# A change to a kernel

A Trainium2 kernel in Tile for eight cores. Each change is traced through the code before it is run; then its result is given, and at the end why.

## The inputs

From the reference program:

~~~python
kernel_name = 'mk_adj_preln_d4_adj_r2_753952'
~~~

The reference program's inputs, by name, type and shape, before any split over the cores:

~~~text
x: bfloat16 [1354, 256]
adj: bfloat16 [1354, 1354]
L0_gnn_Wq: bfloat16 [256, 256]
L0_gnn_bq: bfloat16 [256]
L0_gnn_Wk: bfloat16 [256, 256]
L0_gnn_bk: bfloat16 [256]
L0_gnn_Wv: bfloat16 [256, 256]
L0_gnn_bv: bfloat16 [256]
L1_gnn_W_sa: bfloat16 [256, 256]
L1_gnn_a_sa: bfloat16 [1, 512]
L1_gnn_W_gcnb: bfloat16 [256, 256]
L1_gnn_b_gcnb: bfloat16 [256]
L1_gnn_Wa: bfloat16 [1, 512]
L1_gnn_ba: bfloat16 [1]
L1_gnn_Wb: bfloat16 [1, 512]
L1_gnn_bb: bfloat16 [1]
L2_gnn_W: bfloat16 [256, 256]
L2_gnn_b: bfloat16 [256]
L3_gnn_W: bfloat16 [256, 256]
L3_gnn_U: bfloat16 [256, 256]
~~~

## The kernel

This version passes the check below. Parts that the changes do not touch are left out, as marked.

~~~python
import numpy as np
import ml_dtypes
import concourse.bass as bass
from concourse import mybir
BF = mybir.dt.bfloat16
F32 = mybir.dt.float32
AF = mybir.ActivationFunctionType
OP = mybir.AluOpType
AX = mybir.AxisListType
N, D, NC = 1354, 256, 8
Q = 170
NT = (96, 74)
WT = (96, 80)
NCH = (6, 5)
C0 = (0, 6)
C = 11
BIG = 1.0e30
VW = 258
BANKS = ((0, 3), (3, 3), (6, 3), (9, 2))
TBANKS = (((0, 5), (5, 5), (10, 1)), ((0, 6), (6, 5)))
ALL = [list(range(NC))]
def input_shard_spec():
    return {}
# ... lines 24 to 37 left out
def kernel(tc, ins, outs):
    with tc.manual_schedule():
        _body(tc, ins, outs)
def _body(tc, ins, outs):
# ... lines 42 to 50 left out
    def within(v, lo, hi):
        return nc.s_assert_within(v, lo, hi, skip_runtime_bounds_check_because=why)
# ... lines 53 to 55 left out
    with tc.sbuf_pool(name="sb", bufs=1) as sb, tc.psum_pool(name="ps", bufs=1) as ps:
        def S(shape, dt, name):
            return sb.tile(shape, dt, name=name)
        def bank(name, dt=F32):
            return ps.tile([128, 512 if dt == F32 else 1024], dt, name=name, tag="st", bufs=5)
        def small(name, dt=F32):
            return ps.tile([128, 512 if dt == F32 else 1024], dt, name=name, tag="sm", bufs=3)
        xt = S([96, 2, D], BF, "xt")
# ... lines 64 to 66 left out
        W = {}
        def wtile(nm):
            W[nm] = S([128, 2, D], BF, nm + "_s")
        def loadw(nm, eng):
            if nm not in W:
                wtile(nm)
            eng.dma_start(out=W[nm][:], in_=ins[nm][:, :].rearrange("(k p) f -> p k f", p=128))
        def loadr(nm, n, eng):
            W[nm] = S([1, n], BF, nm + "_s")
            src = ins[nm]
            src = src[:].unsqueeze(0) if len(src.shape) == 1 else src[:, :]
            eng.dma_start(out=W[nm][:], in_=src)
# ... lines 79 to 85 left out
        act.activation(warm_act[:, 0:1], warm_src[0:1, 0:1], AF.Exp)
        def warm(n, cols=512):
            w = small("warm")
            for _ in range(n):
                pe.matmul(w[:, 0:cols], warm_src[:, 0:128], warm_src[:, 0:cols], start=True, stop=True)
        loadw("L0_gnn_Wv", act)
        ident = S([128, 128], BF, "ident")
        onesb = S([128, 176], BF, "onesb")
# ... lines 94 to 100 left out
        ident2 = S([128, 128], BF, "ident2")
# ... lines 102 to 112 left out
        wcol = S([128, 3, 4], BF, "wcol")
# ... lines 114 to 119 left out
        ht = {i: S([128, 2, 176], BF, f"ht{i}") for i in (0, 1, 3)}
        gh = [[S([128, NCH[t], VW if i in (0, 3) else D], BF, f"gh{i}{t}") for t in range(2)] for i in range(4)]
        vn = {i: S([96, 2, D], BF, f"vn{i}") for i in (0, 3)}
        gt0 = [S([128, 2, NC, WT[t]], BF, f"gta{t}") for t in range(2)]
        gt3 = [S([128, 2, NC, WT[t]], BF, f"gtd{t}") for t in range(2)]
        go = [S([NT[t], NC, D], BF, f"go{t}") for t in range(2)]
        vn1 = S([96, 2, VW], BF, "vn1")
        gv1 = [S([128, NCH[t], VW], BF, f"gv1{t}") for t in range(2)]
# ... lines 128 to 141 left out
        with tc.collective(replica_groups=ALL, sems=16, shared_outs=shared) as cc:
            sem = list(cc.sems)
            nsem = [0]
            def send(dst, src, pattern, acquire, **sizes):
                s = sem[nsem[0]]
                nsem[0] += 1
                kw = {"sizes": sizes} if sizes else {}
                inc = cc.remote_dma_broadcast_einops(dst, src, remote_sem=s, repeat=pattern, **kw)
                return (s, inc, acquire)
            def send_all(calls):
                s = sem[nsem[0]]
                total, acquires = 0, []
                for f in calls:
                    i0 = nsem[0]
                    _, inc, acq = f()
                    nsem[0] = i0
                    total += inc
                    acquires += acq
                nsem[0] += 1
                return [(s, total, acquires)]
            def arrive(*tokens):
                for s, inc, acquire in tokens:
                    cc.wait_inc(s, inc, acquire=acquire)
            def send_rows(g, h, t):
                w = WT[t]
                return send(g[t][:, :, 0:D], h[0:w, t, :], "R (a c) f -> S (R a) c f", [g[t][:, :, 0:D]], a=16, c=NCH[t])
            def send_t(g, h, t):
                return send(g[t][:], h[:, :, t * 96:t * 96 + WT[t]], "R p k f -> S p k R f", [g[t][:]])
            def key_t(g, k, c):
                t = 0 if c < 6 else 1
                return g[t][:, k].rearrange("p r f -> p (r f)")[:, c - C0[t]::NCH[t]]
            def key_n(g, c):
                t = 0 if c < 6 else 1
                return g[t][:, c - C0[t]]
            def layernorm(i, src, pre, post, mid=None):
                st, mv, ve, rs, xc = [], [], [], [], []
                for t in range(2):
                    st.append(S([96, 6], F32, f"st{i}{t}"))
                    mv.append(S([96, 2], F32, f"mv{i}{t}"))
                    ve.append(S([96, 1], F32, f"ve{i}{t}"))
                    rs.append(S([96, 1], F32, f"rs{i}{t}"))
                    xc.append(S([96, D], F32, f"xc{i}{t}"))
                def stats(t):
                    dve.bn_stats(st[t][0:NT[t]], src[0:NT[t], t, :])
                def rstd(t):
                    n = NT[t]
                    dve.bn_aggr(mv[t][0:n], st[t][0:n])
                    dve.tensor_scalar(ve[t][0:n], mv[t][0:n, 1:2], 1e-5, None, OP.add)
                    pool.tensor_tensor(rs[t][0:n], ve[t][0:n], mhalf[0:n, 0:1], OP.pow)
                def center(t):
                    n = NT[t]
                    dve.tensor_scalar(xc[t][0:n], src[0:n, t, :], mv[t][0:n, 0:1], 0.0, OP.subtract, OP.max)
                pre(0)
                stats(0)
                rstd(0)
                center(0)
                pre(1)
                stats(1)
                act.mul(hn[i][0:96, 0, :], xc[0][:], rs[0][:])
                send0 = post(0)
                rstd(1)
                if send0:
                    send0()
                center(1)
                if mid:
                    mid(xc)
                dve.tensor_scalar(hn[i][0:74, 1, :], xc[1][0:74], rs[1][0:74], None, OP.mult)
                send1 = post(1)
                if send1:
                    send1()
                return xc, rs
            def transpose_own(i, t, eng):
                n = NT[t]
                pt = small(f"pt{i}{t}", BF)
                v = pt[:, 0:192].rearrange("p (k f) -> p k f", k=2)
                for k in range(2):
                    pe.transpose(v[:, k, 0:n], hn[i][0:n, t, k * 128:k * 128 + 128], ident[0:n, 0:n])
                dst = ht[i][:, :, t * 96:t * 96 + n]
                if eng is act:
                    act.copy(dst, v[:, :, 0:n])
                else:
                    dve.tensor_copy(dst, v[:, :, 0:n])
            def col_of(row_ap, n, p, off):
                for j in range(n):
                    pe.matmul(p[:, off + j:off + j + 1], row_ap[:, j * 128:(j + 1) * 128], onesb[0:1, 0:1],
                              start=True, stop=True, skip_group_check=True)
            def transpose_w(w, dst, tag):
                p = small(tag, BF)
                v = p[:, 0:512].rearrange("p (k f) -> p k f", k=2)
                for dk in range(2):
                    for ek in range(2):
                        pe.transpose(v[:, dk, ek * 128:ek * 128 + 128], w[:, ek, dk * 128:dk * 128 + 128], ident[:])
                act.copy(dst[:], v)
            def matw(lw, rw, dst, scale, tag):
                p = bank(tag)
                v = p[:].rearrange("p (k f) -> p k f", k=2)
                for dk in range(2):
                    for ek in range(2):
                        pe.matmul(v[:, dk, :], lw[:, ek, dk * 128:dk * 128 + 128], rw[:, ek, :],
                                  start=(dk == 0 and ek == 0), stop=(dk == 1 and ek == 1), skip_group_check=True)
                act.mul(dst[:], v, scale)
            def queries(m, hT, t, tag, eng, bias=None):
                n = NT[t]
                p = small(f"{tag}p{t}")
                v = p[:, 0:2 * n].rearrange("p (k f) -> p k f", k=2)
                g = S([128, 2, n], BF, f"{tag}{t}")
                for mk in range(2):
                    for k in range(2):
                        pe.matmul(v[:, mk, :], m[:, k, mk * 128:mk * 128 + 128], hT[:, k, t * 96:t * 96 + n],
                                  start=(mk == 0 and k == 0), stop=(k == 1), skip_group_check=True)
                if bias is None:
                    (act.copy if eng is act else dve.tensor_copy)(g[:], v)
                else:
                    for mk in range(2):
                        if eng is act:
                            act.activation(g[:, mk, :], v[:, mk, :], AF.Identity, bias=bias[:, mk:mk + 1])
                        else:
                            dve.tensor_scalar(g[:, mk, :], v[:, mk, :], bias[:, mk:mk + 1], None, OP.add)
                return g
            def values(i, w, t, eng):
                n = NT[t]
                p = small(f"vp{i}{t}")
                for k in range(2):
                    pe.matmul(p[0:n, 0:D], ht[i][:, k, t * 96:t * 96 + n], w[:, k, :], start=(k == 0), stop=(k == 1))
                (act.copy if eng is act else dve.tensor_copy)(vn[i][0:n, t, :], p[0:n, 0:D])
            Wq, Wk = W["L0_gnn_Wq"], W["L0_gnn_Wk"]
            m0 = S([128, 2, D], BF, "m0")
            matw(Wq, Wk, m0, 1.0 / 16.0, "m0p")
            wvT = S([128, 2, D], BF, "wvT")
            c0 = S([128, 2], F32, "c0")
            e_t0, e_h1, e_h2, e_t3 = [], [], [], []
            adjt = S([128, C, Q], BF, "adjt")
            def adj_blocks(t):
                n = NT[t]
                v = adjn[0:n, t, :].rearrange("p (r f) -> p r f", r=NC)
                dve.tensor_copy(adjb[0][0:n, t], v[:, :, 0:96])
                dve.tensor_copy(adjb[1][0:n, t, :, 0:74], v[:, :, 96:Q])
            adjp = [bank(f"adjp{b}", BF) for b in range(4)]
            def adj_tr(b, t):
                c_, nch = BANKS[b]
                n = NT[t]
                for j in range(nch):
                    kt = 0 if c_ + j < 6 else 1
                    src = adjb[kt][0:n, t].rearrange("p r f -> p (r f)")[:, c_ + j - C0[kt]::NCH[kt]]
                    pe.transpose(adjp[b][:, j * Q + t * 96:j * Q + t * 96 + n], src, ident[0:n, 0:n])
            def adj_evac(b, eng):
                c_, nch = BANKS[b]
                d = adjt[:, c_:c_ + nch, :]
                s = adjp[b][:, 0:nch * Q].rearrange("p (c f) -> p c f", f=Q)
                (act.copy if eng is act else dve.tensor_copy)(d, s)
            c0p = small("c0p")
            def post0(t):
                transpose_own(0, t, act)
                if t == 0:
                    warm(1)
                else:
                    adj_tr(2, 0)
                    adj_tr(3, 0)
                return lambda: e_t0.append(send_t(gt0, ht[0], t))
            def mid0(xc):
                adj_blocks(0)
                adj_tr(0, 0)
                adj_tr(1, 0)
                warm(1, 256)
# ... lines 306 to 312 left out
            adj_blocks(1)
            act.mul(c0[:], c0p[:, 0:2], 1.0 / 16.0)
            adj_tr(0, 1)
            adj_tr(1, 1)
            adj_evac(0, dve)
            adj_evac(1, act)
            g0 = [queries(m0, ht[0], 0, "g0", dve, c0)]
            adj_tr(2, 1)
            adj_tr(3, 1)
            adj_evac(2, dve)
            g0.append(queries(m0, ht[0], 1, "g0", act, c0))
            adj_evac(3, act)
            late = ("L1_gnn_W_gcnb", "L2_gnn_W", "L3_gnn_W", "L3_gnn_U")
            for nm in late:
                wtile(nm)
                pool.memset(W[nm][:, 0, 0:1], 0.0)
            adjc = S([128, 11, 176], BF, "adjc")
            pool.memset(adjc[:, :, 0:6], 0.0)
            pool.memset(adjc[:, :, 170:176], 1.0)
            pool.memset(adjc[:, 10, :], 0.0)
            diagt = S([128, C, Q], BF, "diagt")
            pool.memset(diagt[:, 0, 0:1], 0.0)
            pool.memset(wcol[:, :, 0:1], 0.0)
            for j, nm in enumerate(("L1_gnn_a_sa", "L1_gnn_Wa", "L1_gnn_Wb")):
# ... lines 337 to 355 left out
            pool.memset(srn[:], 0.0)
            def view(tile, t, nch):
                return tile[:, 0:nch * NT[t]].rearrange("p (c f) -> p c f", f=NT[t])
            def open_bank(tag, t, b, lhs, rhs, pads=False):
                c_, nch = TBANKS[t][b]
                n = NT[t]
                st = bank(f"{tag}{t}{b}")
                v = view(st, t, nch)
                pads = pads and c_ + nch > 6
                if pads:
                    pe.matmul(v, ident[:], padc[:, c_:c_ + nch].unsqueeze(2).to_broadcast([128, nch, n]),
                              start=True, stop=False, skip_group_check=True)
                pe.matmul(v, lhs[:], rhs[:, c_:c_ + nch, t * 96:t * 96 + n], start=not pads, stop=False, skip_group_check=True)
                return v
            def softmax(i, s, g, gt_e, between=None, idle=()):
                pm = [S([128, 3, NT[t]], BF, f"pm{i}{t}") for t in range(2)]
                nm = [S([NT[t], 1], BF, f"nm{i}{t}") for t in range(2)]
                et = [S([128, C, NT[t]], BF, f"et{i}{t}") for t in range(2)]
                def dots(t, b, j0=0):
                    c_, nch = TBANKS[t][b]
                    for j in range(j0, nch):
                        for k in range(2):
                            pe.matmul(s[t][b][:, j, :], key_t(gt, k, c_ + j), g[t][:, k, :],
                                      start=False, stop=(j == nch - 1 and k == 1), skip_group_check=True)
                def top(t, b):
                    dve.tensor_reduce(pm[t][:, b, :], s[t][b].rearrange("p c f -> p f c"), AX.X, OP.max)
                def flip(t):
                    p = small(f"mt{i}{t}", BF)
                    for b in range(2):
                        pe.transpose(p[0:NT[t], b * 128:b * 128 + 128], pm[t][:, b, :], ident[:])
                    return p
                def neg(t, p):
                    dve.tensor_reduce(nm[t][:], p[0:NT[t], 0:256], AX.X, OP.max, negate=True)
                def sub(t):
                    n = NT[t]
                    for b, (c_, nch) in enumerate(TBANKS[t]):
                        pe.matmul(s[t][b], nm[t][:].to_broadcast([n, 128]),
                                  ident[0:n, 0:n].unsqueeze(1).to_broadcast([n, nch, n]),
                                  start=False, stop=True, skip_group_check=True)
                    for b, (c_, nch) in enumerate(TBANKS[t]):
                        act.activation(et[t][:, c_:c_ + nch, :], s[t][b], AF.Exp)
                gt, e_t = gt_e
                idle = list(idle) + [None] * 4
                run = lambda f: f() if f else None
                arrive(e_t[0])
                dots(0, 0)
                top(0, 0)
                if between:
                    between[2]()
                    between[0]()
                else:
                    dots(1, 0)
                    top(1, 0)
                arrive(e_t[1])
                dots(0, 2)
                dve.tensor_tensor(pm[0][:, 0, :], s[0][2][:, 0, :], pm[0][:, 0, :], OP.max)
                dots(0, 1)
                top(0, 1)
                if between:
                    between[1]()
                    dots(1, 0)
                    top(1, 0)
                dots(1, 1)
                run(idle[0])
                p0 = flip(0)
                if not between:
                    top(1, 1)
                neg(0, p0)
                if between:
                    top(1, 1)
                run(idle[1])
                if not between:
                    p1 = flip(1)
                    neg(1, p1)
                sub(0)
                if between:
                    p1 = flip(1)
                    neg(1, p1)
                run(idle[2])
                sub(1)
                return et
            def rowsum(tag, et, t):
                p = small(tag)
                for c in range(C):
                    pe.matmul(p[0:NT[t], 0:1], et[:, c, :], onesb[:, 0:1], start=(c == 0), stop=(c == C - 1), skip_group_check=True)
                return p
            def gather(p, g, w, chunks, n, q0=0):
                v = p[:, 0:2 * n].rearrange("p (k f) -> p k f", k=2)
                for c in chunks:
                    for k in range(2):
                        pe.matmul(v[:, k, :], key_n(g, c)[:, k * 128:k * 128 + 128], w[:, c, q0:q0 + n],
                                  start=(c == 0 and k == 0), stop=(c == C - 1), skip_group_check=True)
                return v
            def evac(v, n, name, eng):
                u = S([128, 2, n], BF, name)
                (act.copy if eng is act else dve.tensor_copy)(u[:], v)
                return u
            def attend(p, et, g, t, width):
                n = NT[t]
                for c in range(C):
                    pe.matmul(p[0:n, 0:width], et[t][:, c, :], key_n(g, c)[:, 0:width],
                              start=(c == 0), stop=(c == C - 1), skip_group_check=True)
            def attend_t(tag, p, et, g, den, eng):
                n = NT[1]
                v = gather(small(f"{tag}p"), g, et[1], range(C), n)
                dp = rowsum(f"{tag}d", den[1], 1)
                u = evac(v, n, tag, eng)
                for k in range(2):
                    pe.matmul(p[0:n, k * 128:k * 128 + 128], u[:, k, :], ident[:], start=(k == 0), stop=(k == 1), skip_group_check=True)
                return dp[0:n, 0:1]
            def project(p, u, w, t, start=True):
                n = NT[t]
                for k in range(2):
                    pe.matmul(p[0:n, 0:D], u[:, k, :], w[:, k, :], start=(start and k == 0), stop=(k == 1), skip_group_check=True)
            s0 = [[None] * 3, [None] * 2]
            s0[0][0] = open_bank("s0", 0, 0, ident2, adjt, True)
            def values0():
                values(0, wvT, 0, dve)
                values(0, wvT, 1, act)
                e_h0.extend(send_all([lambda t=t: send_rows(gh[0], vn[0], t) for t in range(2)]))
            def between0():
                s0[0][2] = open_bank("s0", 0, 2, ident2, adjt, True)
                s0[0][1] = open_bank("s0", 0, 1, ident2, adjt, True)
            def between1():
                s0[1][0] = open_bank("s0", 1, 0, ident2, adjt, True)
                s0[1][1] = open_bank("s0", 1, 1, ident2, adjt, True)
            wsT = S([128, 2, D], BF, "wsT")
            whl = S([128, 2, 2], BF, "whl")
            wrb = S([96, D], F32, "wrb")
            wlr_p = []
            def weights1a():
                transpose_w(W["L1_gnn_W_sa"], wsT, "wsp")
            def weights1b():
                p = small("wlrp")
                for k in range(2):
                    pe.matmul(p[0:96, 0:D], wcol[:, 0, 2 + k:3 + k].to_broadcast([128, 96]), wsT[:, k, :],
                              start=(k == 0), stop=(k == 1), skip_group_check=True)
                for m in range(2):
                    for k in range(2):
                        pe.matmul(p[:, D + m:D + m + 1], wsT[:, k, m * 128:m * 128 + 128], wcol[:, 0, k:k + 1],
                                  start=(k == 0), stop=(k == 1), skip_group_check=True)
                wlr_p.append(p)
            e_h0 = []
            bvp = small("bvp")
            xb = S([96, 2, D], F32, "xb")
            def bias_v():
                pe.matmul(bvp[0:96, 0:D], onesb[0:1, 0:96], W["L0_gnn_bv"][:, :], start=True, stop=True)
            et0 = softmax(0, s0, g0, (gt0, e_t0), (between0, between1, values0),
                          [weights1a, bias_v, lambda: (weights1b(), warm(1, 256))])
            for t in range(2):
                dve.tensor_tensor(xb[0:NT[t], t, :], bvp[0:NT[t], 0:D], xt[0:NT[t], t, :], OP.add)
            dve.tensor_scalar(whl[:, 0, :], wlr_p[0][:, D:D + 2], 0.99, None, OP.mult)
            dve.tensor_scalar(wrb[:], wlr_p[0][0:96, 0:D], -0.99, None, OP.mult)
            dve.scalar_tensor_tensor(whl[:, 1, :], wlr_p[0][:, D:D + 2], 0.99, whl[:, 0, :], OP.mult, OP.subtract)
            m1 = S([128, C, Q], BF, "m1")
            dve.tensor_scalar(m1[:], adjt[:], 0.0, BIG, OP.is_equal, OP.mult)
            at = S([128, C, Q], BF, "at")
            dve.tensor_scalar(at[:], adjt[:], 0.0, None, OP.not_equal)
            gb_r = S([1, 2], BF, "gb_r")
            wg = S([128, 4, 2], BF, "wg")
            arrive(*e_h0)
            x1 = S([96, 2, D], F32, "x1")
            rd0 = S([96, 2], F32, "rd0")
            o0 = [bank("o00"), bank("o01")]
            attend(o0[0], et0, gh[0], 0, D + 1)
            den0 = [o0[0][0:96, D:D + 1], attend_t("u01", o0[1], et0, gh[0], et0, act)]
            act.copy(gb_r[:, 0:1], W["L1_gnn_ba"][:])
            act.copy(gb_r[:, 1:2], W["L1_gnn_bb"][:])
            act.copy(wg[:], wcol[:, 1:3, :].rearrange("p w j -> p j w"))
            def pre1(t):
                n = NT[t]
                dve.reciprocal(rd0[0:n, t:t + 1], den0[t])
                dve.scalar_tensor_tensor(x1[0:n, t, :], o0[t][0:n, 0:D], rd0[0:n, t:t + 1], xb[0:n, t, :], OP.mult, OP.add)
            def post1(t):
                e_h1.append(send_rows(gh[1], hn[1], t))
                transpose_own(1, t, act)
                if t == 0:
                    slope(t)
            slb = bank("slb")
            def slope(t):
                n = NT[t]
                for hl in range(2):
                    for k in range(2):
                        pe.matmul(slb[:, t * 96:t * 96 + n], whl[:, hl, k:k + 1].to_broadcast([128, 128]), ht[1][:, k, t * 96:t * 96 + n],
                                  start=(hl == 0 and k == 0), stop=(hl == 1 and k == 1), skip_group_check=True)
            dot_s = S([96, D], F32, "dot_s")
            def dot_r(t, x):
                n = NT[t]
                dve.scalar_tensor_tensor(dot_s[0:n, :], x[0:n], 1.0, wrb[0:n, :], OP.mult, OP.mult, accum_out=dr[0:n, t:t + 1])
            cnt_p = small("cntp")
            for c in range(C):
                pe.matmul(cnt_p[0:1, 0:Q], onesb[:, 0:1], at[:, c, :], start=(c == 0), stop=(c == C - 1), skip_group_check=True)
            cnt = S([1, 2, 176], F32, "cnt")
            pool.memset(cnt[:], 1.0)
            b2f = S([1, D], F32, "b2f")
            pool.tensor_copy(b2f[:], W["L2_gnn_b"][:])
            pb = bank("pb")
            for t in range(2):
                n = NT[t]
                pe.matmul(pb[0:n, t * D:t * D + D], onesb[0:1, 0:n], W["L1_gnn_b_gcnb"][:, :], start=(t == 0), stop=False, skip_group_check=True)
            act.copy(cnt[0:1, 0, 0:Q], cnt_p[0:1, 0:Q])
            warm(3)
            xc1, rs1 = layernorm(1, x1, pre1, post1, lambda xc: dot_r(1, xc[1]))
            dot_r(0, xc1[0])
            for t in (1, 0):
                n = NT[t]
                dve.tensor_tensor(srn[0:n, t:t + 1], dr[0:n, t:t + 1], rs1[t][0:n], OP.mult)
            e_s = send_all([lambda t=t: send(gsr[t][:], srn[0:WT[t], t:t + 1], "R (a c) f -> S (R a) c f", [gsr[t][:]], a=16, c=NCH[t])
                            for t in range(2)])
            tt_p = bank("ttp")
            arrive(e_h1[0])
            gather(tt_p, gh[1], adjt, range(0, 3), Q)
            slope(1)
            act.activation(er[:], srn[:], AF.Exp, scale=1.0 / 99.0)
# ... lines 570 to 580 left out
            def s3_bank(b):
                c_, nch = BANKS[b]
                dve.scalar_tensor_tensor(s3[:, c_:c_ + nch, :], diagt[:, c_:c_ + nch, :], pid16[:, 0:1],
                                         adjt[:, c_:c_ + nch, :], OP.is_equal, OP.add)
# ... lines 585 to 592 left out
            wk = S([128, C, Q], F32, "wk")
            et1 = S([128, C, Q], BF, "et1")
            gth = S([96, 4], F32, "gth")
            el = S([96, 2], F32, "el")
            def span(x, t, b):
                c_, nch = TBANKS[t][b]
                return x[t][:, c_:c_ + nch, :]
            arrive(*e_s)
            pa = [bank("pa0"), bank("pa1")]
            def attend1(chunks):
                for c in chunks:
                    for t in range(2):
                        n = NT[t]
                        pe.matmul(pa[t][0:n, 0:D + 1], et1[:, c, t * 96:t * 96 + n], key_n(gv1, c)[:, 0:D + 1],
                                  start=(c == 0), stop=(c == C - 1), skip_group_check=True)
            def scores1(b):
                c_, nch = BANKS[b]
                for c in range(c_, c_ + nch):
                    kt = 0 if c < 6 else 1
                    dve.scalar_tensor_tensor(wk[:, c, :], slb[:, 0:Q], gsr[kt][:, c - C0[kt], :], m1[:, c, :], OP.subtract, OP.max)
            def exp1(b):
                c_, nch = BANKS[b]
                act.activation(et1[:, c_:c_ + nch, :], wk[:, c_:c_ + nch, :], AF.Exp, scale=-1.0)
            for b in range(4):
                scores1(b)
# ... lines 618 to 621 left out
            for t in range(2):
                n = NT[t]
                for k in range(2):
                    pe.matmul(gate_p[0:n, t * 4 + 2:t * 4 + 3], ht[1][:, k, t * 96:t * 96 + n], whl[:, 0, k:k + 1],
                              start=(t == 0 and k == 0), stop=(k == 1), skip_group_check=True)
                pe.matmul(gate_p[0:n, t * 4:t * 4 + 2], onesb[0:1, 0:n], gb_r[:], start=False, stop=False, skip_group_check=True)
                for k in range(2):
                    pe.matmul(gate_p[0:n, t * 4:t * 4 + 2], ht[1][:, k, t * 96:t * 96 + n], wg[:, 2 + k, :],
                              start=False, stop=False, skip_group_check=True)
            arrive(e_v1[0])
            attend1(range(0, 3))
            for t in range(2):
                n = NT[t]
                for k in range(2):
                    pe.matmul(gate_p[0:n, t * 4:t * 4 + 2], tt[:, k, t * 96:t * 96 + n], wg[:, k, :],
                              start=False, stop=(k == 1), skip_group_check=True)
            attend1(range(3, 6))
            for t in range(2):
                n = NT[t]
                for k in range(2):
                    pe.matmul(pb[0:n, t * D:t * D + D], tt[:, k, t * 96:t * 96 + n], W["L1_gnn_W_gcnb"][:, k, :],
                              start=False, stop=(k == 1), skip_group_check=True)
            exp1(2)
            for t in range(2):
                n = NT[t]
                dve.tensor_scalar(gth[0:n, 2 * t:2 * t + 1], gate_p[0:n, 4 * t:4 * t + 1], -60.0, None, OP.max)
                act.activation(gth[0:n, 2 * t:2 * t + 1], gth[0:n, 2 * t:2 * t + 1], AF.Exp, scale=-1.0)
                act.activation(gth[0:n, 2 * t + 1:2 * t + 2], gate_p[0:n, 4 * t + 1:4 * t + 2], AF.Tanh, scale=0.5)
                act.activation(el[0:n, t:t + 1], gate_p[0:n, 4 * t + 2:4 * t + 3], AF.Exp, scale=1.0 / 99.0)
            exp1(3)
            for t in range(2):
                n = NT[t]
                dve.tensor_scalar(gth[0:n, 2 * t:2 * t + 1], gth[0:n, 2 * t:2 * t + 1], 1.0, None, OP.add)
                dve.tensor_scalar(gth[0:n, 2 * t + 1:2 * t + 2], gth[0:n, 2 * t + 1:2 * t + 2], 0.5, 0.5, OP.mult, OP.add)
                dve.tensor_scalar(el[0:n, t:t + 1], el[0:n, t:t + 1], 1e-5, None, OP.mult)
            yb = S([96, 2, D], F32, "yb")
            y1 = S([96, 2, D], F32, "y1")
            th = [S([96, D], F32, f"th{t}") for t in range(2)]
            x2 = S([96, 2, D], F32, "x2")
            ca = S([96, 2], F32, "ca")
            def y_b(t):
                n = NT[t]
                dve.tensor_scalar(yb[0:n, t, :], pb[0:n, t * D:t * D + D], gth[0:n, 2 * t + 1:2 * t + 2], None, OP.mult)
            def scale_a(pa):
                for t in range(2):
                    n = NT[t]
                    dve.tensor_scalar(ca[0:n, t:t + 1], pa[t][0:n, D:D + 1], el[0:n, t:t + 1], gth[0:n, 2 * t:2 * t + 1], OP.add, OP.mult)
                for t in range(2):
                    dve.reciprocal(ca[0:NT[t], t:t + 1], ca[0:NT[t], t:t + 1])
            def y_a(t, pa):
                n = NT[t]
                dve.scalar_tensor_tensor(y1[0:n, t, :], pa[0:n, 0:D], ca[0:n, t:t + 1], yb[0:n, t, :], OP.mult, OP.add)
                act.activation(th[t][0:n, :], y1[0:n, t, :], AF.Tanh, scale=0.5)
            arrive(e_v1[1])
            attend1(range(6, C))
            for t in range(2):
                y_b(t)
            scale_a(pa)
            for t in range(2):
                y_a(t, pa[t])
            def pre2(t):
                n = NT[t]
                dve.scalar_tensor_tensor(x2[0:n, t, :], th[t][0:n, :], 0.5, x1h[0:n, t, :], OP.mult, OP.add)
            def post2(t):
                e_h2.append(send_rows(gh[2], hn[2], t))
            deg_p = bank("degp")
            for c in range(11):
                pe.matmul(deg_p[0:1, 0:Q], onesb[:, 0:1], ac[:, c, 6:176], start=(c == 0), stop=(c == 10), skip_group_check=True)
            act.copy(cnt[0:1, 1, 0:Q], deg_p[0:1, 0:Q])
            w3T = S([128, 2, D], BF, "w3T")
            transpose_w(W["L3_gnn_W"], w3T, "w3p")
# ... lines 693 to 723 left out
            def pre3(t):
                n = NT[t]
                dve.scalar_tensor_tensor(x3[0:n, t, :], o2[t][0:n, 0:D], rdeg[0:n, t:t + 1], x2[0:n, t, :], OP.mult, OP.add)
            g3 = []
            def post3(t):
                transpose_own(3, t, act)
                if t == 0:
                    s3b[1].append(open_bank("s3", 1, 1, ident, nb3))
                    warm(1, 256)
                g3.append(queries(m3, ht[3], t, "g3", act if t == 0 else dve))
                if t == 0:
                    warm(1)
                return lambda: e_t3.append(send_t(gt3, ht[3], t))
            s3b = [[open_bank("s3", 0, b, ident, nb3) for b in range(3)], [open_bank("s3", 1, 0, ident, nb3)]]
            warm(4)
            layernorm(3, x3, pre3, post3)
            values(3, W["L3_gnn_W"], 0, act)
            values(3, W["L3_gnn_W"], 1, act)
            e_h3 = send_all([lambda t=t: send_rows(gh[3], vn[3], t) for t in range(2)])
            et3 = softmax(3, s3b, g3, (gt3, e_t3), None, [lambda: warm(1), lambda: warm(1), lambda: warm(1)])
            es3 = [S([128, C, NT[t]], BF, f"es3{t}") for t in range(2)]
            for t in range(2):
                for b, (c_, nch) in enumerate(TBANKS[t]):
                    dve.tensor_tensor(span(es3, t, b), span(et3, t, b), s3[:, c_:c_ + nch, t * 96:t * 96 + NT[t]], OP.mult)
            arrive(*e_h3)
            rd3 = S([96, 2], F32, "rd3")
            o3 = [bank("o30"), bank("o31")]
            den30 = rowsum("den30", et3[0], 0)
            attend(o3[0], es3, gh[3], 0, D)
            den3 = [den30[0:96, 0:1], attend_t("u31", o3[1], es3, gh[3], et3, act)]
            e_y = []
# ... lines 755 to 767 left out
~~~

## The check

Each version is built for the chip and then run in the instruction-level simulator with its race detector on. The run must end, and the outputs must be finite and agree with the reference within bounds. A version can fail by a data race, a semaphore race, a deadlock, NaN or inf, wrong values, a read of memory that it has not written, or a refusal by the build. The simulator fills memory that was never written with NaN and refuses most reads of bytes that still belong to an earlier tile. Tile gives a tile its slot at its first write; tiles of one tag take their slots in the order in which the code first writes them, while other ready work may be reordered; a deadlock over slots is found when the kernel is built. The race detector takes semaphore waits and drains, with what follows from them, as order. Queue order serves between TensorE's matmuls and transposes, except in the row-tile case below; on another engine it does not order a compute instruction's write after an earlier compute instruction's read, whatever the distance. It also counts as data races, when nothing orders them, two engines on one PSUM bank and 32-partition quadrant, reads included; two matmuls from different row tiles of one tiling mode into one bank and quadrant; and two Pool instructions in which different Q7 cores both read or both write the same 16 partitions, the cores being counted from each operand's start partition. A wait on an engine's compute instruction covers its earlier compute instructions. Most reads of SBUF or PSUM bytes last written under another tensor's name are refused, padding included.

## Change 1, to the kernel above

~~~diff
--- before.py
+++ after.py
@@ -258,12 +258,14 @@
                         else:
                             dve.tensor_scalar(g[:, mk, :], v[:, mk, :], bias[:, mk:mk + 1], None, OP.add)
                 return g
-            def values(i, w, t, eng):
-                n = NT[t]
-                p = small(f"vp{i}{t}")
-                for k in range(2):
-                    pe.matmul(p[0:n, 0:D], ht[i][:, k, t * 96:t * 96 + n], w[:, k, :], start=(k == 0), stop=(k == 1))
-                (act.copy if eng is act else dve.tensor_copy)(vn[i][0:n, t, :], p[0:n, 0:D])
+            def values(i, w, t, p):
+                n = NT[t]
+                for k in range(2):
+                    pe.matmul(p[0:n, t * D:t * D + D], ht[i][:, k, t * 96:t * 96 + n], w[:, k, :],
+                              start=(t == 0 and k == 0), stop=(k == 1), skip_group_check=True)
+            def values_out(i, t, p, eng):
+                n = NT[t]
+                (act.copy if eng is act else dve.tensor_copy)(vn[i][0:n, t, :], p[0:n, t * D:t * D + D])
             Wq, Wk = W["L0_gnn_Wq"], W["L0_gnn_Wk"]
             m0 = S([128, 2, D], BF, "m0")
             matw(Wq, Wk, m0, 1.0 / 16.0, "m0p")
@@ -321,7 +323,13 @@
             adj_tr(3, 1)
             adj_evac(2, dve)
             g0.append(queries(m0, ht[0], 1, "g0", act, c0))
+            vp0 = small("vp0")
+            for t in range(2):
+                values(0, wvT, t, vp0)
             adj_evac(3, act)
+            for t in range(2):
+                values_out(0, t, vp0, act)
+            e_h0 = send_all([lambda t=t: send_rows(gh[0], vn[0], t) for t in range(2)])
             late = ("L1_gnn_W_gcnb", "L2_gnn_W", "L3_gnn_W", "L3_gnn_U")
             for nm in late:
                 wtile(nm)
@@ -367,18 +375,20 @@
                               start=True, stop=False, skip_group_check=True)
                 pe.matmul(v, lhs[:], rhs[:, c_:c_ + nch, t * 96:t * 96 + n], start=not pads, stop=False, skip_group_check=True)
                 return v
-            def softmax(i, s, g, gt_e, between=None, idle=()):
-                pm = [S([128, 3, NT[t]], BF, f"pm{i}{t}") for t in range(2)]
+            def softmax(i, s, g, gt):
+                pm = [S([128, 2, NT[t]], BF, f"pm{i}{t}") for t in range(2)]
                 nm = [S([NT[t], 1], BF, f"nm{i}{t}") for t in range(2)]
                 et = [S([128, C, NT[t]], BF, f"et{i}{t}") for t in range(2)]
-                def dots(t, b, j0=0):
+                def dots(t, b, j0=0, j1=9):
                     c_, nch = TBANKS[t][b]
-                    for j in range(j0, nch):
+                    for j in range(j0, min(j1, nch)):
                         for k in range(2):
                             pe.matmul(s[t][b][:, j, :], key_t(gt, k, c_ + j), g[t][:, k, :],
                                       start=False, stop=(j == nch - 1 and k == 1), skip_group_check=True)
                 def top(t, b):
                     dve.tensor_reduce(pm[t][:, b, :], s[t][b].rearrange("p c f -> p f c"), AX.X, OP.max)
+                def fold():
+                    dve.tensor_tensor(pm[0][:, 0, :], s[0][2][:, 0, :], pm[0][:, 0, :], OP.max)
                 def flip(t):
                     p = small(f"mt{i}{t}", BF)
                     for b in range(2):
@@ -392,48 +402,10 @@
                         pe.matmul(s[t][b], nm[t][:].to_broadcast([n, 128]),
                                   ident[0:n, 0:n].unsqueeze(1).to_broadcast([n, nch, n]),
                                   start=False, stop=True, skip_group_check=True)
+                def exp(t):
                     for b, (c_, nch) in enumerate(TBANKS[t]):
                         act.activation(et[t][:, c_:c_ + nch, :], s[t][b], AF.Exp)
-                gt, e_t = gt_e
-                idle = list(idle) + [None] * 4
-                run = lambda f: f() if f else None
-                arrive(e_t[0])
-                dots(0, 0)
-                top(0, 0)
-                if between:
-                    between[2]()
-                    between[0]()
-                else:
-                    dots(1, 0)
-                    top(1, 0)
-                arrive(e_t[1])
-                dots(0, 2)
-                dve.tensor_tensor(pm[0][:, 0, :], s[0][2][:, 0, :], pm[0][:, 0, :], OP.max)
-                dots(0, 1)
-                top(0, 1)
-                if between:
-                    between[1]()
-                    dots(1, 0)
-                    top(1, 0)
-                dots(1, 1)
-                run(idle[0])
-                p0 = flip(0)
-                if not between:
-                    top(1, 1)
-                neg(0, p0)
-                if between:
-                    top(1, 1)
-                run(idle[1])
-                if not between:
-                    p1 = flip(1)
-                    neg(1, p1)
-                sub(0)
-                if between:
-                    p1 = flip(1)
-                    neg(1, p1)
-                run(idle[2])
-                sub(1)
-                return et
+                return et, dots, top, fold, flip, neg, sub, exp
             def rowsum(tag, et, t):
                 p = small(tag)
                 for c in range(C):
@@ -450,9 +422,9 @@
                 u = S([128, 2, n], BF, name)
                 (act.copy if eng is act else dve.tensor_copy)(u[:], v)
                 return u
-            def attend(p, et, g, t, width):
-                n = NT[t]
-                for c in range(C):
+            def attend(p, et, g, t, width, chunks=range(C)):
+                n = NT[t]
+                for c in chunks:
                     pe.matmul(p[0:n, 0:width], et[t][:, c, :], key_n(g, c)[:, 0:width],
                               start=(c == 0), stop=(c == C - 1), skip_group_check=True)
             def attend_t(tag, p, et, g, den, eng):
@@ -467,58 +439,70 @@
                 n = NT[t]
                 for k in range(2):
                     pe.matmul(p[0:n, 0:D], u[:, k, :], w[:, k, :], start=(start and k == 0), stop=(k == 1), skip_group_check=True)
+            def open0(t, b):
+                s0[t][b] = open_bank("s0", t, b, ident2, adjt, True)
             s0 = [[None] * 3, [None] * 2]
-            s0[0][0] = open_bank("s0", 0, 0, ident2, adjt, True)
-            def values0():
-                values(0, wvT, 0, dve)
-                values(0, wvT, 1, act)
-                e_h0.extend(send_all([lambda t=t: send_rows(gh[0], vn[0], t) for t in range(2)]))
-            def between0():
-                s0[0][2] = open_bank("s0", 0, 2, ident2, adjt, True)
-                s0[0][1] = open_bank("s0", 0, 1, ident2, adjt, True)
-            def between1():
-                s0[1][0] = open_bank("s0", 1, 0, ident2, adjt, True)
-                s0[1][1] = open_bank("s0", 1, 1, ident2, adjt, True)
             wsT = S([128, 2, D], BF, "wsT")
             whl = S([128, 2, 2], BF, "whl")
             wrb = S([96, D], F32, "wrb")
-            wlr_p = []
-            def weights1a():
-                transpose_w(W["L1_gnn_W_sa"], wsT, "wsp")
-            def weights1b():
-                p = small("wlrp")
-                for k in range(2):
-                    pe.matmul(p[0:96, 0:D], wcol[:, 0, 2 + k:3 + k].to_broadcast([128, 96]), wsT[:, k, :],
-                              start=(k == 0), stop=(k == 1), skip_group_check=True)
-                for m in range(2):
-                    for k in range(2):
-                        pe.matmul(p[:, D + m:D + m + 1], wsT[:, k, m * 128:m * 128 + 128], wcol[:, 0, k:k + 1],
-                                  start=(k == 0), stop=(k == 1), skip_group_check=True)
-                wlr_p.append(p)
-            e_h0 = []
-            bvp = small("bvp")
             xb = S([96, 2, D], F32, "xb")
-            def bias_v():
-                pe.matmul(bvp[0:96, 0:D], onesb[0:1, 0:96], W["L0_gnn_bv"][:, :], start=True, stop=True)
-            et0 = softmax(0, s0, g0, (gt0, e_t0), (between0, between1, values0),
-                          [weights1a, bias_v, lambda: (weights1b(), warm(1, 256))])
-            for t in range(2):
-                dve.tensor_tensor(xb[0:NT[t], t, :], bvp[0:NT[t], 0:D], xt[0:NT[t], t, :], OP.add)
-            dve.tensor_scalar(whl[:, 0, :], wlr_p[0][:, D:D + 2], 0.99, None, OP.mult)
-            dve.tensor_scalar(wrb[:], wlr_p[0][0:96, 0:D], -0.99, None, OP.mult)
-            dve.scalar_tensor_tensor(whl[:, 1, :], wlr_p[0][:, D:D + 2], 0.99, whl[:, 0, :], OP.mult, OP.subtract)
+            at = S([128, C, Q], BF, "at")
             m1 = S([128, C, Q], BF, "m1")
-            dve.tensor_scalar(m1[:], adjt[:], 0.0, BIG, OP.is_equal, OP.mult)
-            at = S([128, C, Q], BF, "at")
-            dve.tensor_scalar(at[:], adjt[:], 0.0, None, OP.not_equal)
             gb_r = S([1, 2], BF, "gb_r")
             wg = S([128, 4, 2], BF, "wg")
-            arrive(*e_h0)
             x1 = S([96, 2, D], F32, "x1")
             rd0 = S([96, 2], F32, "rd0")
-            o0 = [bank("o00"), bank("o01")]
-            attend(o0[0], et0, gh[0], 0, D + 1)
-            den0 = [o0[0][0:96, D:D + 1], attend_t("u01", o0[1], et0, gh[0], et0, act)]
+            pool.tensor_scalar(m1[:], adjt[:], 0.0, BIG, OP.is_equal, OP.mult)
+            open0(0, 0)
+            et0, dots, top, fold, flip, neg, sub, exp = softmax(0, s0, g0, gt0)
+            arrive(e_t0[0])
+            dots(0, 0)
+            top(0, 0)
+            dve.tensor_scalar(at[:], adjt[:], 0.0, None, OP.not_equal)
+            open0(0, 2)
+            open0(0, 1)
+            arrive(e_t0[1])
+            dots(0, 2)
+            fold()
+            dots(0, 1)
+            top(0, 1)
+            open0(1, 0)
+            open0(1, 1)
+            dots(1, 0, 0, 3)
+            f0 = flip(0)
+            neg(0, f0)
+            dots(1, 0, 3)
+            top(1, 0)
+            dots(1, 1)
+            top(1, 1)
+            sub(0)
+            exp(0)
+            transpose_w(W["L1_gnn_W_sa"], wsT, "wsp")
+            f1 = flip(1)
+            neg(1, f1)
+            bvp = small("bvp")
+            pe.matmul(bvp[0:96, 0:D], onesb[0:1, 0:96], W["L0_gnn_bv"][:, :], start=True, stop=True)
+            for t in range(2):
+                dve.tensor_tensor(xb[0:NT[t], t, :], bvp[0:NT[t], 0:D], xt[0:NT[t], t, :], OP.add)
+            arrive(*e_h0)
+            o0 = [bank("o00"), None]
+            attend(o0[0], et0, gh[0], 0, D + 1, range(0, 6))
+            sub(1)
+            exp(1)
+            attend(o0[0], et0, gh[0], 0, D + 1, range(6, C))
+            o0[1] = bank("o01")
+            den0 = [o0[0][0:96, D:D + 1], None]
+            wp = small("wlrp")
+            for k in range(2):
+                pe.matmul(wp[0:96, 0:D], wcol[:, 0, 2 + k:3 + k].to_broadcast([128, 96]), wsT[:, k, :],
+                          start=(k == 0), stop=(k == 1), skip_group_check=True)
+            for m in range(2):
+                for k in range(2):
+                    pe.matmul(wp[:, D + m:D + m + 1], wsT[:, k, m * 128:m * 128 + 128], wcol[:, 0, k:k + 1],
+                              start=(k == 0), stop=(k == 1), skip_group_check=True)
+            den0[1] = attend_t("u01", o0[1], et0, gh[0], et0, act)
+            act.mul(whl[:, 0, :], wp[:, D:D + 2], 0.99)
+            act.mul(wrb[:], wp[0:96, 0:D], -0.99)
             act.copy(gb_r[:, 0:1], W["L1_gnn_ba"][:])
             act.copy(gb_r[:, 1:2], W["L1_gnn_bb"][:])
             act.copy(wg[:], wcol[:, 1:3, :].rearrange("p w j -> p j w"))
@@ -526,6 +510,8 @@
                 n = NT[t]
                 dve.reciprocal(rd0[0:n, t:t + 1], den0[t])
                 dve.scalar_tensor_tensor(x1[0:n, t, :], o0[t][0:n, 0:D], rd0[0:n, t:t + 1], xb[0:n, t, :], OP.mult, OP.add)
+                if t == 1:
+                    dve.scalar_tensor_tensor(whl[:, 1, :], wp[:, D:D + 2], 0.99, whl[:, 0, :], OP.mult, OP.subtract)
             def post1(t):
                 e_h1.append(send_rows(gh[1], hn[1], t))
                 transpose_own(1, t, act)
@@ -553,9 +539,11 @@
             for t in range(2):
                 n = NT[t]
                 pe.matmul(pb[0:n, t * D:t * D + D], onesb[0:1, 0:n], W["L1_gnn_b_gcnb"][:, :], start=(t == 0), stop=False, skip_group_check=True)
-            act.copy(cnt[0:1, 0, 0:Q], cnt_p[0:1, 0:Q])
             warm(3)
-            xc1, rs1 = layernorm(1, x1, pre1, post1, lambda xc: dot_r(1, xc[1]))
+            def mid1(xc):
+                dot_r(1, xc[1])
+                act.copy(cnt[0:1, 0, 0:Q], cnt_p[0:1, 0:Q])
+            xc1, rs1 = layernorm(1, x1, pre1, post1, mid1)
             dot_r(0, xc1[0])
             for t in (1, 0):
                 n = NT[t]
@@ -599,12 +587,16 @@
                 return x[t][:, c_:c_ + nch, :]
             arrive(*e_s)
             pa = [bank("pa0"), bank("pa1")]
-            def attend1(chunks):
+            def attend1(t, chunks):
+                n = NT[t]
                 for c in chunks:
-                    for t in range(2):
-                        n = NT[t]
-                        pe.matmul(pa[t][0:n, 0:D + 1], et1[:, c, t * 96:t * 96 + n], key_n(gv1, c)[:, 0:D + 1],
-                                  start=(c == 0), stop=(c == C - 1), skip_group_check=True)
+                    pe.matmul(pa[t][0:n, 0:D + 1], et1[:, c, t * 96:t * 96 + n], key_n(gv1, c)[:, 0:D + 1],
+                              start=(c == 0), stop=(c == C - 1), skip_group_check=True)
+            def branch_b(t):
+                n = NT[t]
+                for k in range(2):
+                    pe.matmul(pb[0:n, t * D:t * D + D], tt[:, k, t * 96:t * 96 + n], W["L1_gnn_W_gcnb"][:, k, :],
+                              start=False, stop=(k == 1), skip_group_check=True)
             def scores1(b):
                 c_, nch = BANKS[b]
                 for c in range(c_, c_ + nch):
@@ -628,32 +620,32 @@
                 for k in range(2):
                     pe.matmul(gate_p[0:n, t * 4:t * 4 + 2], ht[1][:, k, t * 96:t * 96 + n], wg[:, 2 + k, :],
                               start=False, stop=False, skip_group_check=True)
-            arrive(e_v1[0])
-            attend1(range(0, 3))
             for t in range(2):
                 n = NT[t]
                 for k in range(2):
                     pe.matmul(gate_p[0:n, t * 4:t * 4 + 2], tt[:, k, t * 96:t * 96 + n], wg[:, k, :],
                               start=False, stop=(k == 1), skip_group_check=True)
-            attend1(range(3, 6))
-            for t in range(2):
-                n = NT[t]
-                for k in range(2):
-                    pe.matmul(pb[0:n, t * D:t * D + D], tt[:, k, t * 96:t * 96 + n], W["L1_gnn_W_gcnb"][:, k, :],
-                              start=False, stop=(k == 1), skip_group_check=True)
+            arrive(e_v1[0])
+            attend1(0, range(0, 6))
+            branch_b(0)
+            attend1(1, range(0, 6))
             exp1(2)
+            exp1(3)
             for t in range(2):
                 n = NT[t]
                 dve.tensor_scalar(gth[0:n, 2 * t:2 * t + 1], gate_p[0:n, 4 * t:4 * t + 1], -60.0, None, OP.max)
-                act.activation(gth[0:n, 2 * t:2 * t + 1], gth[0:n, 2 * t:2 * t + 1], AF.Exp, scale=-1.0)
                 act.activation(gth[0:n, 2 * t + 1:2 * t + 2], gate_p[0:n, 4 * t + 1:4 * t + 2], AF.Tanh, scale=0.5)
                 act.activation(el[0:n, t:t + 1], gate_p[0:n, 4 * t + 2:4 * t + 3], AF.Exp, scale=1.0 / 99.0)
-            exp1(3)
-            for t in range(2):
-                n = NT[t]
+            for t in range(2):
+                n = NT[t]
+                act.activation(gth[0:n, 2 * t:2 * t + 1], gth[0:n, 2 * t:2 * t + 1], AF.Exp, scale=-1.0)
+            for t in range(2):
+                n = NT[t]
+                dve.tensor_scalar(gth[0:n, 2 * t + 1:2 * t + 2], gth[0:n, 2 * t + 1:2 * t + 2], 0.5, 0.5, OP.mult, OP.add)
+            for t in range(2):
+                n = NT[t]
+                dve.tensor_scalar(el[0:n, t:t + 1], el[0:n, t:t + 1], 1e-5, None, OP.mult)
                 dve.tensor_scalar(gth[0:n, 2 * t:2 * t + 1], gth[0:n, 2 * t:2 * t + 1], 1.0, None, OP.add)
-                dve.tensor_scalar(gth[0:n, 2 * t + 1:2 * t + 2], gth[0:n, 2 * t + 1:2 * t + 2], 0.5, 0.5, OP.mult, OP.add)
-                dve.tensor_scalar(el[0:n, t:t + 1], el[0:n, t:t + 1], 1e-5, None, OP.mult)
             yb = S([96, 2, D], F32, "yb")
             y1 = S([96, 2, D], F32, "y1")
             th = [S([96, D], F32, f"th{t}") for t in range(2)]
@@ -662,22 +654,22 @@
             def y_b(t):
                 n = NT[t]
                 dve.tensor_scalar(yb[0:n, t, :], pb[0:n, t * D:t * D + D], gth[0:n, 2 * t + 1:2 * t + 2], None, OP.mult)
-            def scale_a(pa):
-                for t in range(2):
-                    n = NT[t]
-                    dve.tensor_scalar(ca[0:n, t:t + 1], pa[t][0:n, D:D + 1], el[0:n, t:t + 1], gth[0:n, 2 * t:2 * t + 1], OP.add, OP.mult)
-                for t in range(2):
-                    dve.reciprocal(ca[0:NT[t], t:t + 1], ca[0:NT[t], t:t + 1])
+            def scale_a(t, pa):
+                n = NT[t]
+                dve.tensor_scalar(ca[0:n, t:t + 1], pa[0:n, D:D + 1], el[0:n, t:t + 1], gth[0:n, 2 * t:2 * t + 1], OP.add, OP.mult)
+                dve.reciprocal(ca[0:n, t:t + 1], ca[0:n, t:t + 1])
             def y_a(t, pa):
                 n = NT[t]
                 dve.scalar_tensor_tensor(y1[0:n, t, :], pa[0:n, 0:D], ca[0:n, t:t + 1], yb[0:n, t, :], OP.mult, OP.add)
                 act.activation(th[t][0:n, :], y1[0:n, t, :], AF.Tanh, scale=0.5)
             arrive(e_v1[1])
-            attend1(range(6, C))
+            attend1(0, range(6, C))
+            branch_b(1)
+            attend1(1, range(6, C))
             for t in range(2):
                 y_b(t)
-            scale_a(pa)
-            for t in range(2):
+            for t in range(2):
+                scale_a(t, pa[t])
                 y_a(t, pa[t])
             def pre2(t):
                 n = NT[t]
@@ -737,10 +729,34 @@
             s3b = [[open_bank("s3", 0, b, ident, nb3) for b in range(3)], [open_bank("s3", 1, 0, ident, nb3)]]
             warm(4)
             layernorm(3, x3, pre3, post3)
-            values(3, W["L3_gnn_W"], 0, act)
-            values(3, W["L3_gnn_W"], 1, act)
+            vp3 = small("vp3")
+            for t in range(2):
+                values(3, W["L3_gnn_W"], t, vp3)
+                values_out(3, t, vp3, act)
             e_h3 = send_all([lambda t=t: send_rows(gh[3], vn[3], t) for t in range(2)])
-            et3 = softmax(3, s3b, g3, (gt3, e_t3), None, [lambda: warm(1), lambda: warm(1), lambda: warm(1)])
+            et3, dots, top, fold, flip, neg, sub, exp = softmax(3, s3b, g3, gt3)
+            arrive(e_t3[0])
+            dots(0, 0)
+            top(0, 0)
+            dots(1, 0)
+            top(1, 0)
+            arrive(e_t3[1])
+            dots(0, 2)
+            fold()
+            dots(0, 1)
+            top(0, 1)
+            dots(1, 1)
+            warm(1)
+            f0 = flip(0)
+            top(1, 1)
+            neg(0, f0)
+            warm(1)
+            f1 = flip(1)
+            neg(1, f1)
+            sub(0)
+            exp(0)
+            sub(1)
+            exp(1)
             es3 = [S([128, C, NT[t]], BF, f"es3{t}") for t in range(2)]
             for t in range(2):
                 for b, (c_, nch) in enumerate(TBANKS[t]):
~~~

### Trace

1. Hunks in order.
- `values` now takes a PSUM tile and writes columns `t * D` on; `values_out` copies to `vn`.
- Layer 0 values, `vp0` (tag "sm") and the `e_h0` send move ahead of `late`.
- `softmax` returns its closures; `pm` shrinks from 3 to 2; `dots` gains `j1`; the exponentials leave `sub`.
- `attend` takes `chunks`.
- Layer 0 is unrolled: `m1` goes to Pool, `at` moves up, `o00` starts before `sub(1)`, `wlrp` is written later, and `whl[:, 0]` and `wrb` move to ScalarE.
- `pre1(1)` writes `whl[:, 1]`.
- The copy out of `cnt_p` goes to `mid1`.
- `attend1`, `branch_b`, the gate and `scale_a` are reordered.
- Layer 3 uses one `vp3` and its softmax is unrolled.

2. Can the t=0 and t=1 groups share one bank in `values`? For t=0, k=0, `start=(t == 0 and k == 0)` is true on `p[0:96, 0:256]`. The Trainium skill's PSUM page says such a matmul clears the written bits of the whole 2 KiB bank over the quadrants written, here 0-95. For t=0, k=1 it adds. For t=1, k=0 there is no start, and columns 256-511 on 74 partitions round to quadrants 0-95, whose bits are clear, so it overwrites; k=1 adds. 512 fp32 fill exactly one bank. Reads are `p[0:96, 0:256]` and `p[0:74, 256:512]`, all written. The order is right.

3. In layer 3, `values_out(3, 0, vp3, act)` lies between the two groups. ScalarE reads the bank while PE wants to write other columns. Both touch one tile, so the framework's bank tracker serializes them. The t=1 group writes only columns 256-511, so the t=0 data stay intact. Closed.

4. The earlier send: does it have its sources? `values(0, wvT, t, vp0)` reads `ht[0]`, written by `transpose_own(0, t, act)` for both t, which `queries(..., 0, ...)` and `queries(..., 1, ...)` already needed before. `wvT` and rows 74-79 of `vn[0]` (sent because `WT[1]` is 80) are written in lines left out, as is column D of `gh[0]`. Whether any of these lies in lines 337-355 cannot be seen and stays a residual risk. `send_all` takes the next semaphore index identically on every core, and `arrive(*e_h0)` waits on that same token. A changed numbering alone makes no shared semaphore.

5. Name check. `e_h0` is bound before use and its old `e_h0 = []` is gone. `s0` is filled after `softmax` is called in part, but closures index `s[t][b]` when called: `open0(0,0)` before `dots(0,0)`; `open0(0,2)` and `open0(0,1)` before theirs; `open0(1,*)` before `dots(1,0,0,3)`. The `gt` parameter replaces the unpacked pair. The second set of `dots`, `sub`, `exp` comes from a fresh call.

6. `pm` with two rows: `top(0,0)` writes row 0; `fold()` merges chunk 10 from bank 2 into row 0; `top(0,1)` writes row 1. `flip` reads rows 0 and 1 only. For t=1 rows 0 and 1 come from two tops. `dots(1,0,0,3)` runs j=0..2 and `dots(1,0,3)` runs j=3..5, `min(9,6)=6`; no chunk is repeated or missed. `flip(0)` needs `top(0,1)`, already issued. `dots(0,2)` and `dots(0,1)`, which need chunk 6 and up, follow `arrive(e_t0[1])`. `dots(1,1)` too.

7. "st" slots, five. The five s0 banks fill them. `o00` is first written by `attend(..., range(0, 6))`. Does that wait on something behind it in PE? Bank `s0[0][0]` is last read by `exp(0)`, which needs `sub(0)`; both are issued before. `et0[0]` needs the same. `sub(1)` needs `neg(1, f1)`, a DVE read of `mt01`, also earlier. `o01` takes another t=0 bank, also freed by `exp(0)`. `attend` first chunk c=0 starts, c=10 stops, and c=6..10 continue the same accumulation. `pb`, `slb`, `ttp` follow with `s0[1][*]` freed by `exp(1)`. No cycle.

8. "sm" slots, three, in first-write order: `mt00`, `wsp`, `mt01`, `bvp`, `wlrp`, `u01p`, `u01d`, `cntp`, `warm`, `pt10`, `pt11`. `mt00`, `wsp`, `mt01` and `bvp` have their readers right after them. `wlrp` now lives until `whl[:, 1]` in `pre1(1)`; `u01d` until `dve.reciprocal(rd0[0:n, t:t + 1], den0[t])` of t=1; `cntp` until `mid1`. So at `warm(3)` all three slots can be held. Is that a deadlock?

9. The waiting instruction is a PE matmul of `warm`. Its release needs DVE `pre1(0)`, `stats(0)`, `bn_aggr`, the `ve` add, `center(0)`, `pre1(1)`. These read `o00`, `o01`, `u01d`, `xb`, `wp` and `whl[:, 0]`. `o01` and `u01d` are finished by PE matmuls before `cntp`. `whl[:, 0]` comes from `act.mul`, issued before the layer norm and dependent only on `wp`. `center` does not need Pool's `rs`. Nothing there needs a PE instruction from `warm` on, so DVE reaches `pre1(1)` and frees two slots. If slots rotate strictly, `cntp` itself waits on `wlrp`'s slot, with the same DVE chain and the same end.

10. Afterwards `warm` takes one freed slot and `pt10` another, with `cntp` still held. `pt10` needs `hn[1]` from `act.mul(hn...)`, ahead of its PE transpose. The `act.copy(cnt...)` in `mid1` follows `post(0)` and waits for `cnt_p` and the Pool memset only. `pt11` comes after it. DVE up to `pre1(1)` needs nothing behind PE's slot wait, so the build should find no cycle.

11. `slope(0)` in `post1(0)` reads `whl[:, 0]` and `whl[:, 1]`. `layernorm` runs `pre(1)` before `post(0)`, so `whl[:, 1]` is written before the read. `dot_r` reads `wrb`, written earlier by ScalarE. ScalarE and DVE reads of `wp` are ordered through `whl[:, 0]`, and `wrb`'s read is a same-bank cross-engine pair that the tracker orders. The DVE operation has one PSUM input.

12. `pool.tensor_scalar(m1[:], adjt[:], ...)`: both operands are SBUF, bf16, 128 partitions from 0, so Pool's lack of PSUM access does not matter and each Q7 core stays in its own partitions. `adjt` is complete after `adj_evac(3, act)`. `scores1` reads `m1` far later. The Trainium skill does not say that Pool refuses `is_equal`.

13. Layer 1: `attend1(t, range(0, 6))` needs `et1` banks 0 and 1; the exps for these precede, in the block before the gates (partly left out). `exp1(2)` and `exp1(3)` come before `range(6, C)`. Each `pa[t]` still starts at c=0. `branch_b` adds into `pb`, both t before `y_b`. `tt` has its writers in lines that precede both old and new reads. `gth[2t]`: max, Exp, add 1; `gth[2t+1]`: Tanh, then half plus half; `el` times 1e-5, all before `scale_a`. `ca` is the same expression per t.

14. Layer 3 repeats the old order without `between`, with one `warm` less. Both `flip`s come after their tops; `exp(0)` after `sub(0)`, `exp(1)` after `sub(1)`.

15. No fault stands. The riskiest point is the slot wait of `warm(3)`, closed by `pre1(1)` on DVE, which depends on nothing behind it in PE. Left over are the unseen writers of the `vn[0]` pads and `wvT`, and the Pool form of `tensor_scalar`. The forecast is a pass.

Verdict before the run: it passes the check (chance of passing: 72 in 100).

### Result

The version passed the check.

## Why change 1 passed

A near version read memory that it had not written, or went out of bounds:

~~~text
concourse.bass_interp.WorkerFailure: Worker process crashed during simulation: 1 (exit code 1), 2 (exit code 1), 3 (exit code 1), 4 (exit code 1), 5 (exit code 1), 6 (exit code 1), 7 (exit code 1), 8 (exit code 1)
Worker 1 raised RuntimeError: Attempt to read data for sbuf tensor whl_357 (id: 85) accessed memory that's uninitialized
(The other workers' errors are in this exception's `raised`, and on stderr.)
~~~

From that version to this one:

~~~diff
--- before.py
+++ after.py
@@ -511,4 +511,6 @@
                 dve.reciprocal(rd0[0:n, t:t + 1], den0[t])
                 dve.scalar_tensor_tensor(x1[0:n, t, :], o0[t][0:n, 0:D], rd0[0:n, t:t + 1], xb[0:n, t, :], OP.mult, OP.add)
+                if t == 1:
+                    dve.scalar_tensor_tensor(whl[:, 1, :], wp[:, D:D + 2], 0.99, whl[:, 0, :], OP.mult, OP.subtract)
             def post1(t):
                 e_h1.append(send_rows(gh[1], hn[1], t))
@@ -540,5 +542,4 @@
             warm(3)
             def mid1(xc):
-                dve.scalar_tensor_tensor(whl[:, 1, :], wp[:, D:D + 2], 0.99, whl[:, 0, :], OP.mult, OP.subtract)
                 dot_r(1, xc[1])
                 act.copy(cnt[0:1, 0, 0:Q], cnt_p[0:1, 0:Q])
~~~

The riskiest move is the write of `whl[:, 1, :]`, which went from before the layer norm into its callbacks. In `slope(t)` the loop `for hl in range(2)` passes `whl[:, hl, k:k + 1]` to the matmul, so both rows are read. `post1(0)` calls `slope(0)`.

`layernorm` runs `pre(0)`, then `pre(1)`, then `send0 = post(0)`, and calls `mid(xc)` only after `center(1)`. In the passing version the write stands in `pre1` under `if t == 1:`, ahead of `post(0)`. Its inputs are ready as well: the matmuls into `wp` and `act.mul(whl[:, 0, :], wp[:, D:D + 2], 0.99)` come before the call of `layernorm`.

The near version differs only in having that instruction in `mid1`. There `slope(0)` met row 1 with no earlier writer. The message names the tensor, `whl_357`, and "uninitialized", but not the reading instruction; in the printed code the `hl = 1` matmuls of `slope(0)` are the only reads of row 1 ahead of its write in `mid1`.

The rule comes from the code's call order together with the message: in straight code like this, a matmul operand needs its writer earlier in program order, since Tile by itself draws a dependency only to a write already traced. The kernel before the change wrote both rows before `layernorm`.

On a chip. No chip run of this version is shown, and a pass in the simulator leaves that open.

The trace in hindsight. The forecast was right. Step 11 decided it: "`layernorm` runs `pre(1)` before `post(0)`", so row 1 of `whl` has its writer. The near version's failure confirms that reading.

Step 6 is false in "`dots(0,2)` and `dots(0,1)`, which need chunk 6 and up": `TBANKS[0][1]` is `(5, 5)`, so `dots(0,1)` takes chunks 5 to 9, and chunk 5 comes from `gt0[0]`. Both calls still follow `arrive(e_t0[1])`.

The pass settles the slot question of steps 8 to 10 for the build, and the doubts on `wvT`, the pads of `vn[0]` and Pool's `tensor_scalar` for this check. Steps 4 and 13 rested partly on left-out lines.

To carry over. When a write moves into a callback of a helper such as `layernorm`, list the order in which the helper calls its callbacks and check that the write precedes the first callback that reads any part of the tensor that it writes.
